# A change to a kernel

A Trainium2 kernel in raw Bass. Each change is traced through the code before it is run; then its result is given, and at the end why.

## The inputs

The reference program's inputs, by name, type and shape:

~~~text
L0_attn_x: float32 [4, 1024, 256]
L0_attn_Wq: float32 [256, 256]
L0_attn_Wk: float32 [256, 256]
L0_attn_Wv: float32 [256, 256]
L0_ffn_theta: float32 [256, 256]
L0_ffn_phi: float32 [256, 256]
L0_ffn_theta_noise: float32 [256, 256]
L0_ffn_phi_noise: float32 [256, 256]
L1_attn_w_qkv: float32 [3, 16, 16, 256]
L1_attn_w_o: float32 [256, 256]
L1_ffn_w1_w: float32 [1024, 256]
L1_ffn_w1_s: float32 [1024]
L1_ffn_w2_w: float32 [1024, 256]
L1_ffn_w2_s: float32 [1024]
L1_ffn_h1_w: float32 [1024, 1024]
L1_ffn_h1_s: float32 [1024]
L1_ffn_h2_w: float32 [1024, 1024]
L1_ffn_h2_s: float32 [1024]
L1_ffn_w3_w: float32 [256, 1024]
L1_ffn_w3_s: float32 [256]
~~~

## The kernel

This version passes the check below. Parts that the changes do not touch are left out, as marked.

~~~python
from contextlib import ExitStack
import concourse.bass as bass
import numpy as np
from concourse import mybir
B, S, D = 4, 1024, 256
HID = 1024
H, DK = 16, 16
P = 128
BANK = 512
KC = D // P
HC = HID // P
ST = S // P
HALF = 4
# ... lines 14 to 34 left out
G = 4
NST = 4
STEPS = [(c, j) for c in range(S // BANK) for j in range(4 * (c + 1))]
NS = len(STEPS)
LEAD = NS + 5
# ... lines 40 to 46 left out
GRP = 4
# ... lines 48 to 60 left out
    def wait_ge(self, sem, value):
        if value > self.met.get(sem.name, 0):
            self.met[sem.name] = value
            self.e.wait_ge(sem, value)
class Ring:
    def __init__(self, banks):
        self.banks, self.turn, self.holder, self.bank, self.before = list(banks), 0, {}, {}, {}
    def take(self, unit):
        b = self.banks[self.turn % len(self.banks)]
        self.turn += 1
# ... lines 71 to 79 stand in the diff
def order_first():
    out, outs = [], []
    pre = [[("stats1", b, h) for h in range(2)] for b in range(B)]
    out += [("stats1", 0, 0), ("stats1", 0, 1), ("weights1",), ("xload", 2), ("apply1", 0, 0), ("apply1", 0, 1),
            ("tr1", 0, 0, 0), ("tr1", 0, 0, 1), ("stats1", 1, 0), ("tr1", 0, 1, 0), ("tr1", 0, 1, 1)]
    def project(b):
        return ([("val1", b, t) for t in range(0, ST, 2)] + [("qk1", b, half, c) for half in range(2) for c in range(KC)])
    vals = project(0)[:ST // 2]
    out += vals[:1] + [("fold1", 0), ("fold1", 1)] + vals[1:] + project(0)[ST // 2:] + [("apply1", 1, 0)]
# ... lines 89 to 91 left out
    for b in range(B):
        side = [[] for _ in range(ST)]
        if b + 1 < B:
            n = b + 1
            p = project(n)
            side = [[("tr1", n, 0, 0), ("tr1", n, 0, 1), ("stats1", n, 1), p[4]], [p[5], ("apply1", n, 1)],
                    [("tr1", n, 1, 0), ("tr1", n, 1, 1)], [p[0]], [p[6]], [p[1], p[7]], [p[2]], [p[3]]]
        if b + 2 < B:
            side[ST - 2].append(("stats1", b + 2, 0))
            side[ST - 1].append(("apply1", b + 2, 0))
        for i in range(ST):
# ... lines 103 to 110 left out
            if n:
                out.append(("weigh1", pb, pi))
                if pi % HALF == HALF - 1:
                    outs += [("ostats1", pb, pi // HALF), None, ("oapply1", pb, pi // HALF)]
            if outs:
                if outs[0]:
                    out.append(outs[0])
                    if outs[0][0] == "oapply1":
                        out.append(("add1", *outs[0][1:]))
                outs = outs[1:]
            if trig:
                out.append(trig.pop(0))
                if not trig:
                    out += [("rload", loads.pop(0)), ("rload", loads.pop(0))]
            else:
                if rnd:
                    out.append(("weighed", rnd.pop(0)))
                    if loads:
                        out.append(("rload", loads.pop(0)))
    for n in rnd:
        out.append(("weighed", n))
        if loads:
            out.append(("rload", loads.pop(0)))
    out += [("rden1", B - 1, ST - 1), ("turn1", B - 1, ST - 1, 0), ("turn1", B - 1, ST - 1, 1), ("weigh1", B - 1, ST - 1)]
# ... lines 135 to 173 stand in the diff
        return [("load3", b, half), ("begin stats3", b, half), ("stats3", b, half), ("apply3", b, half, 0),
                ("apply3", b, half, 1), ("tr3", b, half, 0), ("tr3", b, half, 1)]
    def proj(b, half):
        return [("qk3", b, half, m, c) for m in range(2) for c in range(KC)] + [("val3", b, half, t) for t in (0, 2)]
    follow = {"tr3": "trsplit3", "qk3": "qksplit3", "unturn3": "attn3", "otr3": "otrsplit3", "putmax3": "sendmax3"}
    first = {"tr3": "trlo3", "qk3": "qklo3"}
    out, late = [("weights3",)], []
    def run(units):
        for u in units:
# ... lines 183 to 192 left out
    def at(steps, units):
        for step, unit in zip(steps, units, strict=True):
# ... lines 195 to 202 left out
    for b in range(B):
        s0, end = b * G * NS, (b + 1) * G * NS
# ... lines 205 to 208 left out
        second = (7, 4, 5, 6, 8, 9, 10, 13, 14) if b + 1 < B else (7, 4, 6, 5, 7, 8, 9, 12, 13)
        at([end + n for n in (-4, -4, -2, -1, 0, 1, 2, 5, 6, *second)], post)
# ... lines 211 to 217 left out
    for s in range(-LEAD, total + 18):
        step = []
        steps.append(step)
        products, units, ahead = [], [], divmod(s + LEAD, NS) if s + LEAD < total else None
        for pair in range(2):
            if ahead:
                i, k0, width = MAXBLOCKS[ahead[1]]
                products += [("score3", *ahead, pair, side) for side in range(2)]
                units.append(("max3", *ahead, pair))
            if 0 <= s < total:
                products += [("st3", s, pair, side) for side in range(2)]
        if 0 <= s < total and STEPS[s % NS][1] * P >= STEPS[s % NS][0] * BANK:
            units.append(("mask3", s))
        if 0 <= s - 2 < total:
            units.append(("pv3", s - 2))
        finish, late = late, []
        for u in products + finish + units + plan.get(s, []):
            step.append(u)
            if u[0] in follow:
                late.append((follow[u[0]], *u[1:]))
            if u[0] == "oapply3" and u[3]:
                step.append(("add3", *u[1:3]))
# ... lines 240 to 244 left out
def order_third_and_fourth():
    out, steps = order_third()
    for s in range(-LEAD, SPLIT):
        out += steps.pop(0)
# ... lines 249 to 255 left out
    for k in range(LEAD):
        out += steps.pop(0)
        out += gates.pop(0) if k else [("tr4", 0, 0), ("trlo4", 0, 0), ("tr4", 0, 1), ("trlo4", 0, 1)]
    out += sum(gates, [])
    rest = steps
    def ahead(n):
        return [[("stats4", n)], [("apply4", n)],
                [("tr4", n, 0), ("trlo4", n, 0), ("tr4", n, 1), ("trlo4", n, 1)], []]
    side = ahead(1)
    for layer in range(2):
        for half in range(2):
            for c in range(HC):
                if rest:
                    units = rest.pop(0)
                    out += units + [("h2load",)] * (("pv3", STEPS3 - 1) in units)
# ... lines 271 to 274 left out
            out += side.pop(0)
    out += [u for oc in range(GRP) for u in (("silu4", 1, oc), ("gate4", 1, oc))]
    for n in range(1, 2 * B):
# ... lines 278 to 281 left out
        outs = [("ostats4", n - 1), ("oapply4", n - 1), ("add4", n - 1)]
# ... lines 283 to 285 left out
        side = [side[0], side[1] + outs[:1], side[2] + outs[1:], []]
        for layer in range(2):
            for half in range(2):
                out.append(("dense4", n, layer, half))
                out += side.pop(0)
# ... lines 291 to 293 left out
    return out + [("ostats4", 2 * B - 1), ("oapply4", 2 * B - 1), ("add4", 2 * B - 1), ("done4",)]
def sandwich(nc, x_in, wq0, wk0, wv0, theta, phi, theta_n, phi_n, wqkvT, woT, w1T, w2T, h1T, h2T,
             w3T, s1, s2, sh1, sh2, s3, out):
    ctx = ExitStack()
    with ctx:
        orders = {"first": order_first(), "second": order_second(), "fourth": order_third_and_fourth()}
        count, at, of_kind = {}, {}, {}
        for name in orders:
            for unit in orders[name]:
                group = GROUPS.get(unit[0], unit[0])
                count[group] = count.get(group, 0) + 1
                at[(name, "end") if unit == ("end",) else unit] = count[group]
                of_kind.setdefault(unit[0], []).append(unit)
        hands_back = {"tr1": "dve", "fold1": "dve", "qk1": "dve", "val1": "dve", "centre": "dve", "turn1": "dve", "weigh1": "act",
                      "tr2": "dve trlo2", "tile2": "act", "tr3": "act", "qk3": "act", "val3": "act",
                      "st3": "act", "putmax3": "dve sendmax3", "unturn3": "dve attn3", "otr3": "act", "wo3": "act",
                      "max3": "dve", "keep3": "dve", "tr4": "all", "tsilu4": "dve", "silu4": "act", "gate4": "dve", "dense4": "act", "last4": "dve"}
# ... lines 311 to 315 left out
        for unit in orders["second"]:
            if unit[0] in hands_back:
                ring2.take(unit)
        for unit in orders["fourth"]:
# ... lines 320 to 331 left out
            elif unit[0] in ("tr4", "tsilu4", "silu4", "gate4", "last4"):
# ... lines 333 to 335 left out
        last_st3 = {s: max((("st3", s, *head) for head in HEADS), key=at.get) for s in range(B * G * NS)}
        def stacked(g):
            return sem(f"stacked {g % NST}"), 16 * 12 * (g // NST + 1 + (g % NST == 0))
        splits = [u for u in orders["fourth"] if u[0] in ("tr3", "qk3", "otr3") and (u[0] == "otr3" or u[1])]
        split_of = {"tr3": "trsplit3", "qk3": "qksplit3", "otr3": "otrsplit3"}
# ... lines 341 to 344 left out
        def split_done(kind, b, *unit):
            return done("pool", split_of[kind], b, *unit) if b else done("dve", {"tr3": "trlo3", "qk3": "qklo3"}[kind], b, *unit)
# ... lines 347 to 351 left out
        def done(engine, *unit):
            return sem(f"{engine} {GROUPS.get(unit[0], unit[0])}"), at[unit]
        def nth(engine, kind, n):
            if n >= 0 and kind in GROUPS:
                return done(engine, *of_kind[kind][n])
            return sem(f"{engine} {GROUPS.get(kind, kind)}"), max(n + 1, 0)
        def mark(engine, kind):
            return sem(f"{engine} {GROUPS.get(kind, kind)}"), 1
        def back(ring, unit):
# ... lines 361 to 364 left out
            if before[0] in ("tr3", "qk3") and before[1] == 0:
                engine = {"tr3": "dve trlo3", "qk3": "dve qklo3"}[before[0]]
            if engine == "all":
                engine = "dve trlo4" if fast_form["now"] else "act tr4"
            if before[0] == "dense4":
                return sem("act dense4"), GRP * (at[before[:-1]] - 1) + before[-1] + 1
            engine, _, kind = engine.partition(" ")
            return done(engine, *((kind,) + before[1:] if kind else before))
        class Tally:
# ... lines 374 to 378 left out
            def last(self):
# ... lines 380 to 390 left out
        moments = {way: [sb(ctx, f"{name}_{way}", [P, HALF, *more]) for name, more in
                         (("stat", [6]), ("mv", [2]), ("var", []), ("rstd", []), ("term", []))] for way in ("in", "out")}
# ... lines 393 to 400 left out
        with ExitStack() as ph:
            y1 = sb(ph, "y1", [P, 2, HALF, D])
            flat_y = y1[:, :, :, :].rearrange("p h t d -> p (h t d)")
            xT1 = [[sb(ph, f"xT0_{i}{k}", [P, KC, S], f32r) for k in ("hi", "lo")] for i in range(2)]
            qT = [[sb(ph, f"qT{i}_{k}", [P, KC, S], f32r) for k in ("hi", "lo")] for i in range(2)]
            wm = [sb(ph, f"wm_{k}", [P, KC, D], f32r) for k in ("hi", "lo")]
# ... lines 407 to 416 left out
        with ExitStack() as ph:
            rstd2 = sb(ph, "rstd2", [P, 2 * B, HALF])
            y2 = sb(ph, "y2", [P, 2, HALF, D])
# ... lines 420 to 490 left out
        def perform(order, does):
            for unit in orders[order]:
                if unit[0] in does:
                    does[unit[0]](*unit[1:])
        def barrier(e, w, name, *own):
            for wait in own:
                w.wait_ge(*wait)
            e.drain().then_inc(sem("layers"), 1)
            w.wait_ge(sem("layers"), 5 * at[(name, "end")])
# ... lines 500 to 515 left out
        def tensor(e):
# ... lines 517 to 525 left out
            def tr1(b, h, c):
# ... lines 527 to 529 left out
                w.wait_ge(*done("dve", "apply1", b, h))
# ... lines 531 to 533 left out
                m.then_inc(*mark("pe", "tr1"))
# ... lines 535 to 541 left out
            def qk1(b, h, c):
# ... lines 543 to 545 left out
                w.wait_ge(*done("dve", "tr1", b, h, 1))
                cols = slice(h * BANK, (h + 1) * BANK)
                mm3(psum[:, ring1.bank[u], :],
                    [((wm[0][:, k, c * P:(c + 1) * P], wm[1][:, k, c * P:(c + 1) * P]),
                      (X[0][:, k, cols], X[1][:, k, cols])) for k in range(KC)]).then_inc(*mark("pe", "qk1"))
            def val1(b, t):
# ... lines 552 to 555 left out
                w.wait_ge(*done("dve", "tr1", b, 1, 1))
# ... lines 557 to 561 left out
            def scores1(b, i):
# ... lines 563 to 566 left out
                w.wait_ge(*done("dve", "qk1", b, 1, 1))
# ... lines 568 to 600 left out
            perform("first", {"centre": centre, "tr1": tr1, "fold1": fold1, "qk1": qk1, "val1": val1, "scores1": scores1, "turn1": turn1, "weigh1": weigh1,
                              "end": lambda: barrier(e, w, "first")})
            def tr2(n, c):
# ... lines 604 to 608 left out
                m.then_inc(*mark("pe", "tr2"))
            def tile2(n, t):
                u = ("tile2", n, t)
                T, tok = xT2[n % 2], slice(t * P, (t + 1) * P)
                w.wait_ge(*back(ring2, u))
                w.wait_ge(*done("dve", "trlo2", n, 1))
                mm3(psum[:, ring2.bank[u], :], [((T[0][:, c, tok], T[1][:, c, tok]), (trig[0][:, c, :], trig[1][:, c, :]))
                                                for c in range(KC)]).then_inc(*mark("pe", "tile2"))
            def verdict():
                w.wait_ge(*done("dve", "verdict"))
                e.matmul(psum[0:1, 0, 0:1], cnt[:, :], one[:, :], start=True, stop=True).then_inc(*mark("pe", "verdict"))
            perform("second", {"tr2": tr2, "tile2": tile2, "verdict": verdict, "end": lambda: barrier(e, w, "second")})
            def tr3(b, h, c):
# ... lines 622 to 629 left out
                m.then_inc(*mark("pe", "tr3"))
            def qk3(b, h, m, c):
                u = ("qk3", b, h, m, c)
                w.wait_ge(*done("dve", "weights3"))
                w.wait_ge(*back(ring3, u))
                w.wait_ge(*split_done("tr3", b, h, 1))
                o = m * D + c * P
                mm3(psum[:, ring3.bank[u], :], [((wa[0][:, k, o:o + P], wa[1][:, k, o:o + P]), (xT3[0][:, k, :], xT3[1][:, k, :]))
                                                for k in range(KC)]).then_inc(*mark("pe", "qk3"))
            def val3(b, h, t):
                u = ("val3", b, h, t)
                w.wait_ge(*back(ring3, u))
                w.wait_ge(*split_done("tr3", b, h, 1))
# ... lines 643 to 647 left out
            def begin3():
                w.wait_ge(*done("dve", "trlo3", 0, 1, 1))
# ... lines 650 to 706 left out
            def wo3(b, h, t):
                u = ("wo3", b, h, t)
                w.wait_ge(*back(ring3, u))
                w.wait_ge(*done("pool", "otrsplit3", b, h, t))
# ... lines 711 to 715 left out
            thirds = {"tr3": tr3, "qk3": qk3, "val3": val3, "begin3": begin3, "score3": score3, "putmax3": putmax3, "st3": st3,
                      "pv3": pv3, "unturn3": unturn3, "otr3": otr3, "wo3": wo3}
            def fourth(f):
                split = "dve trlo4" if f.fast else "act tr4"
                def ready4(*unit):
                    engine, _, kind = split.partition(" ")
                    return done(engine, kind, *unit)
                def tr4(n, c):
                    u = ("tr4", n, c)
# ... lines 725 to 728 left out
                    m.then_inc(*mark("pe", "tr4"))
                def gated(kind, name, n, oc):
                    u = (kind, n, oc)
                    w.wait_ge(sem(f"load {name}"), 16)
                    w.wait_ge(*back(ring4, u))
                    bank, cols, last = ring4.bank[u], slice(oc * P, (oc + 1) * P), (KC - 1, len(f.parts) - 1)
                    for c in range(KC):
                        w.wait_ge(*ready4(n, c))
                        for k, xT in enumerate(f.xT):
                            m = e.matmul(psum[:, bank, :], f.W[name][:, c, cols], xT[n % 2][:, c, :], start=(c, k) == (0, 0),
                                         stop=(c, k) == last)
                    m.then_inc(*mark("pe", kind))
                def hidden(i, n, layer, c):
                    kind = ("gate4", "dense4", "dense4")[layer]
                    if kind == "gate4":
# ... lines 744 to 746 left out
                    if f.fast:
                        return nth("dve", f"{kind} lo", nr)
                    return nth("dve", "gate4", nr) if kind == "gate4" else nth("act", "dense4", nr)
                def part4(n, layer, half, c):
                    i, name = (n + layer) % 2, ("h1", "h2")[layer]
                    w.wait_ge(sem(f"load {name}"), 16)
                    ocs, last = range(half * GRP, (half + 1) * GRP), (HC - 1, len(f.parts) - 1)
                    w.wait_ge(*hidden(i, n, layer, c))
                    for q, oc in enumerate(ocs):
# ... lines 756 to 758 left out
                        for k, h in enumerate(f.hid[i]):
                            m = e.matmul(psum[:, ring4.bank[u], :], f.W[name][:, c, oc * P:(oc + 1) * P], h[:, c, :],
                                         start=(c, k) == (0, 0), stop=(c, k) == last)
# ... lines 762 to 766 left out
                def last4(n, t):
                    u = ("last4", n, t)
                    i, tok, last = n % 2, slice(t * P, (t + 1) * P), (HC - 1, len(f.parts) - 1)
                    w.wait_ge(sem("load w3"), 16)
                    w.wait_ge(*back(ring4, u))
                    for c in range(HC):
                        w.wait_ge(*hidden(i, n, 2, c))
                        for k, h in enumerate(f.hid[i]):
                            m = e.matmul(psum[:, ring4.bank[u], 0:D], h[:, c, tok], f.W["w3"][:, c, :], start=(c, k) == (0, 0),
                                         stop=(c, k) == last)
                    m.then_inc(*mark("pe", "last4"))
                perform("fourth", {**thirds, "tr4": tr4, "silu4": lambda n, oc: gated("silu4", "w1", n, oc), "part4": part4,
# ... lines 779 to 781 left out
        def scalar(e):
# ... lines 783 to 788 left out
            def tr1(b, h, c):
                w.wait_ge(*done("pe", "tr1", b, h, c))
                if b > 1:
                    w.wait_ge(*done("pe", "scores1", b - 2, ST - 1))
                e.activation(xT1[b % 2][0][:, c, h * BANK:(h + 1) * BANK], psum[:, ring1.bank["tr1", b, h, c], :],
                             ACT.Copy).then_inc(*mark("act", "tr1"))
# ... lines 795 to 797 left out
            def qk1(b, h, c):
                w.wait_ge(*done("pe", "qk1", b, h, c))
                if b > 1:
                    w.wait_ge(*done("pe", "scores1", b - 2, ST - 1))
                e.activation(qT[b % 2][0][:, c, h * BANK:(h + 1) * BANK], psum[:, ring1.bank["qk1", b, h, c], :],
                             ACT.Copy).then_inc(*mark("act", "qk1"))
# ... lines 804 to 826 left out
            def weigh1(b, i):
# ... lines 828 to 830 left out
                if b:
                    w.wait_ge(*done("pool", "add1", b - 1, half))
# ... lines 833 to 849 left out
                             accum_out=changed[:, n:n + 1]).then_inc(*mark("act", "weighed"))
            perform("first", {"weights1": weights1, "tr1": tr1, "fold1": fold1, "qk1": qk1, "val1": val1, "exps1": exps1, "turn1": turn1,
                              "weigh1": weigh1, "sines": sines, "waves": waves, "weighed": weighed,
                              "end": lambda: barrier(e, w, "first")})
            def tr2(n, c):
                w.wait_ge(*done("pe", "tr2", n, c))
                if n > 1:
                    w.wait_ge(*done("pe", "tile2", n - 2, HALF - 1))
                e.activation(xT2[n % 2][0][:, c, :], psum[:, ring2.bank["tr2", n, c], :], ACT.Copy).then_inc(*mark("act", "tr2"))
# ... lines 859 to 871 stand in the diff
                def part(n):
                    w.wait_ge(*done("dve began", kind, n))
                    e.activation(var[:, :], mv[:, :, 1], ACT.Sqrt, bias=eps[:, :]).then_inc(*mark("act", kind))
                return part
            def stats2t():
                w.wait_ge(*done("dve began", "stats2t"))
                e.activation(moments["in"][2][:, :], moments["in"][1][:, :, 1], ACT.Sqrt,
# ... lines 879 to 885 stand in the diff
            perform("second", {"tr2": tr2, "tile2": tile2, "root2": root2, "stats2": std("in", "stats2"),
                               "ostats2": std("out", "ostats2"), "stats2t": stats2t, "oapply2": oapply2,
                               "end": lambda: barrier(e, w, "second")})
            def weights3():
                for name, hi, raw in (("wqkv", wa[0], raw_wa), ("wo", wo[0], raw_wo)):
                    w.wait_ge(sem(f"load {name}"), 16)
                    e.activation(hi[:, :, :], raw, ACT.Copy).then_inc(*mark("act", "weights3"))
            def tr3(b, h, c):
                bank = ring3.bank["tr3", b, h, c]
                w.wait_ge(*done("pe", "tr3", b, h, c))
                if b:
                    dst, free = raw_of(("tr3", b, h, c))
# ... lines 898 to 902 left out
                e.activation(dst, psum[:, bank, :], ACT.Copy).then_inc(*mark("act", "tr3"))
            def qk3(b, h, m, c):
                w.wait_ge(*done("pe", "qk3", b, h, m, c))
                if b:
                    dst, free = raw_of(("qk3", b, h, m, c))
# ... lines 908 to 910 left out
                e.activation(dst, psum[:, ring3.bank["qk3", b, h, m, c], :], ACT.Copy).then_inc(*mark("act", "qk3"))
# ... lines 912 to 952 left out
            thirds = {"weights3": weights3, "tr3": tr3, "qk3": qk3, "val3": val3, "stack3": stack3,
                      "putmax3": putmax3, "st3": st3, "otr3": otr3, "wo3": wo3}
            def fourth(f):
# ... lines 956 to 962 left out
                def tr4(n, c):
                    w.wait_ge(*done("pe", "tr4", n, c))
                    if n == 1:
                        w.wait_ge(*done("pool", "add3", B - 1, 1))
                    if n > 1:
                        w.wait_ge(*done("pe", "gate4", n - 2, HC - 1))
                    e.activation(f.xT[0][n % 2][:, c, :], psum[:, ring4.bank["tr4", n, c], :], ACT.Copy).then_inc(*mark("act", "tr4"))
# ... lines 970 to 1009 left out
                perform("fourth", {**thirds, "tr4": tr4, "tsilu4": tsilu4, "silu4": silu4, "gate4": lambda n, oc: n and split4(n, oc),
# ... lines 1011 to 1013 left out
        for unit in orders["fourth"]:
            if unit[0] == "gate4":
                raw_turns.append(("gate4 lo", unit[1] * HC + unit[2]))
            elif unit[0] == "dense4":
                raw_turns += [("dense4 lo", (2 * unit[1] + unit[2]) * HC + unit[3] * GRP + q) for q in range(GRP)]
# ... lines 1019 to 1031 left out
        def vector(e):
            w, own = Waits(e), Tally("dve own")
            def moments_of(way, src, tiles=range(HALF)):
                stat, mv = moments[way][:2]
# ... lines 1036 to 1042 left out
                    if t < HALF - 1:
                        m.then_inc(*own.up())
                return m
            def guess(way, kind):
                _, mv, var, rstd, term = moments[way]
                w.wait_ge(*own.last())
                e.tensor_scalar(var[:, :], mv[:, :, 1], EPS, None, ALU.add).then_inc(*own.up())
                w.wait_ge(*own.last())
                e.tensor_scalar(term[:, :].bitcast(i32), var[:, :].bitcast(i32), 1, None, ALU.logical_shift_right).then_inc(*own.up())
# ... lines 1052 to 1060 stand in the diff
            def normalise(way, src, dst, tiles=range(HALF)):
                _, mv, _, rstd, _ = moments[way]
                for t in tiles:
                    m = e.tensor_scalar(dst(t), src(t), mv[:, t, 0:1], rstd[:, t:t + 1], ALU.subtract, ALU.mult)
                return m
            def low(kind, dst, src, hi):
                return e.tensor_tensor(dst, src, plain(hi), ALU.subtract).then_inc(*mark("dve", kind))
            def x_tiles(b, h):
                t0 = b * ST + HALF * h
                return lambda t: x[:, t0 + t, :]
            def stats1(b, h):
                way = "out" if (b, h) == (0, 1) else "in"
                w.wait_ge(sem(f"half {2 * b + h}"), 16)
                if (b, h) == (1, 0):
                    w.wait_ge(*done("dve", "apply1", 0, 0))
                elif (b, h) > (1, 0):
                    w.wait_ge(*done("dve", "apply1", *((b, 0) if h else (b - 1, 1))))
                moments_of(way, x_tiles(b, h)).then_inc(*own.up())
                guess(way, "stats1")
            def apply1(b, h):
                apart = (b, h) == (0, 1)
                way, dst = ("out", spare1) if apart else ("in", shared)
                w.wait_ge(*done("pool", "stats1", b, h))
                if not apart and b:
                    w.wait_ge(*done("pe", "tr1", *((b, 0) if h else (b - 1, 1) if b > 1 else (0, 0)), 1))
                normalise(way, x_tiles(b, h), lambda t: dst[:, t, :]).then_inc(*mark("dve", "apply1"))
# ... lines 1087 to 1092 left out
            def tr1(b, h, c):
                w.wait_ge(*done("act", "tr1", b, h, c))
                cols = slice(h * BANK, (h + 1) * BANK)
                low("tr1", xT1[b % 2][1][:, c, cols], psum[:, ring1.bank["tr1", b, h, c], :], xT1[b % 2][0][:, c, cols])
# ... lines 1097 to 1099 left out
            def qk1(b, h, c):
                w.wait_ge(*done("act", "qk1", b, h, c))
                cols, T = slice(h * BANK, (h + 1) * BANK), qT[b % 2]
                low("qk1", T[1][:, c, cols], psum[:, ring1.bank["qk1", b, h, c], :], T[0][:, c, cols])
# ... lines 1104 to 1108 left out
            def scores1(b, i):
# ... lines 1110 to 1115 left out
                w.wait_ge(*own.last())
                e.tensor_scalar(nb[:, k:k + 1], mx[:, k:k + 1], -SC0, None, ALU.mult).then_inc(*mark("dve", "scores1"))
            def rden1(b, i):
# ... lines 1119 to 1122 left out
                e.reciprocal(rden[:, k:k + 1], den[:, k:k + 1]).then_inc(*mark("dve", "rden1"))
# ... lines 1124 to 1128 left out
            def ostats1(b, h):
                w.wait_ge(*done("act", "weigh1", b, HALF * h + HALF - 1))
                w.wait_ge(*(done("dve", "oapply1", *((b, 0) if h else (b - 1, 1))) if (b, h) != (0, 0) else done("dve", "apply1", 0, 1)))
# ... lines 1132 to 1136 left out
            def trig_part(n, k):
                ang = angles[n]
                quarter, shift = (0.25, float(np.pi / 2)) if n == 0 else (0.0, 0.0)
                w.wait_ge(sem("load trig"), 32 * (n + 1))
                if k == 0:
                    e.tensor_tensor(ang, ang, noise, ALU.add).then_inc(*own.up())
                    w.wait_ge(*own.last())
                    e.tensor_scalar(turns, ang, 1 / TWO_PI, quarter, ALU.mult, ALU.add).then_inc(*own.up())
                    w.wait_ge(*own.last())
                    m = e.tensor_scalar(turns, turns, ROUND, None, ALU.add)
                elif k == 1:
                    w.wait_ge(*done("dve", "trig", n, 0))
                    e.tensor_scalar(turns, turns, -ROUND, None, ALU.add).then_inc(*own.up())
                    w.wait_ge(*own.last())
                    e.scalar_tensor_tensor(ang, turns, -C1, ang, ALU.mult, ALU.add).then_inc(*own.up())
                    w.wait_ge(*own.last())
                    m = e.scalar_tensor_tensor(ang, turns, -C2, ang, ALU.mult, ALU.add)
                else:
                    w.wait_ge(*done("dve", "trig", n, 1))
                    e.scalar_tensor_tensor(ang, turns, -C3, ang, ALU.mult, ALU.add).then_inc(*own.up())
                    w.wait_ge(*own.last())
                    e.tensor_scalar(ang, ang, shift, PI_BELOW, ALU.add, ALU.min).then_inc(*own.up())
                    w.wait_ge(*own.last())
                    m = e.tensor_scalar(ang, ang, -PI_BELOW, None, ALU.max)
                m.then_inc(*mark("dve", "trig"))
            def centre():
                w.wait_ge(*done("pe", "centre"))
                for n, ang in enumerate(angles):
                    a = ang.rearrange("p (c d) -> p c d", c=KC)
                    shift = psum[:, ring1.bank["centre",], n * D:(n + 1) * D].unsqueeze(1).to_broadcast([P, KC, D])
                    m = e.tensor_tensor(a, a, shift, ALU.add)
                m.then_inc(*mark("dve", "centre"))
            def waves():
                for n, ang in enumerate(angles):
                    w.wait_ge(*nth("act", "waves", n))
                    m = e.tensor_tensor(trig[1][:, :, n * D:(n + 1) * D], ang.rearrange("p (c d) -> p c d", c=KC),
                                        plain(trig[0][:, :, n * D:(n + 1) * D]), ALU.subtract)
                m.then_inc(*mark("dve", "waves"))
            perform("first", {"stats1": stats1, "apply1": apply1, "centre": centre, "weights1": weights1,
                              "tr1": tr1, "fold1": fold1, "qk1": qk1, "val1": val1, "scores1": scores1, "rden1": rden1, "turn1": turn1,
                              "ostats1": ostats1, "oapply1": oapply1, "trig": trig_part, "waves": waves, "end": lambda: barrier(e, w, "first")})
# ... lines 1178 to 1192 stand in the diff
            def trlo2(n, c):
                w.wait_ge(*done("act", "tr2", n, c))
                low("trlo2", xT2[n % 2][1][:, c, :], psum[:, ring2.bank["tr2", n, c], :], xT2[n % 2][0][:, c, :])
            def power2(n, t):
                w.wait_ge(*done("act", "tile2", n, t))
                if n > 1:
                    w.wait_ge(*done("act", "root2", n - 2))
                e.tensor_tensor(pw[:, n % 2, t, :], sq[:, t % 2, 0:D], sq[:, t % 2, D:2 * D], ALU.add).then_inc(*mark("dve", "power2"))
            def ostats2(n):
                w.wait_ge(*done("act", "root2", n))
# ... lines 1203 to 1216 stand in the diff
                    w.wait_ge(*nth("act", "weights3", n))
                    e.tensor_tensor(parts[1][:, :, :], raw, plain(parts[0][:, :, :]), ALU.subtract).then_inc(*own.up())
                e.memset(later[:, 0:BANK - P], 0.0).then_inc(*own.up())
                e.tensor_copy(later[:, BANK - P:], tri16[:, :]).then_inc(*own.up())
                w.wait_ge(*own.last())
                e.nop().then_inc(*mark("dve", "weights3"))
            def source3(b, h):
                return ("out", xr[:, :, :]) if (b, h) == (0, 1) else ("in", shared)
            def begin_stats3(b, h):
                way, buf = source3(b, h)
# ... lines 1227 to 1229 left out
                moments_of(way, lambda t: buf[:, t, :], range(2))
            def stats3(b, h):
                way, buf = source3(b, h)
                moments_of(way, lambda t: buf[:, t, :], range(2, 4)).then_inc(*own.up())
                guess(way, "stats3")
            def apply3(b, h, part):
                way, buf = source3(b, h)
                w.wait_ge(*done("pool", "stats3", b, h))
                normalise(way, lambda t: buf[:, t, :], lambda t: buf[:, t, :],
                          range(2 * part, 2 * part + 2)).then_inc(*mark("dve", "apply3"))
            def trlo3(b, h, c):
                w.wait_ge(*done("act", "tr3", b, h, c))
                low("trlo3", xT3[1][:, c, :], psum[:, ring3.bank["tr3", b, h, c], :], xT3[0][:, c, :])
            def qklo3(b, h, m, c):
                w.wait_ge(*done("act", "qk3", b, h, m, c))
                cols = slice(h * BANK, (h + 1) * BANK)
                low("qklo3", nat[m][1][:, c, cols], psum[:, ring3.bank["qk3", b, h, m, c], :], nat[m][0][:, c, cols])
            def max3(g, n, pair):
# ... lines 1248 to 1252 left out
                else:
                    w.wait_ge(*done("dve", "weights3"))
                    w.wait_ge(*nth("dve", "max3", at["max3", g, n, pair] - 3))
                    for side in range(2):
                        w.wait_ge(*done("pe", "score3", g, n, pair, side))
                        m = e.tensor_tensor_reduce(masked[:, 2 * pair + side, 0:width], psum[:, bank + side, 0:width], later[:, BANK - width:], 1.0,
                                                   LEAST, ALU.add, ALU.max, mxs[:, g % 2, k0 // BANK, side, pair, i:i + 1])
# ... lines 1260 to 1274 left out
            def attn3(g, c):
# ... lines 1276 to 1279 left out
                e.reciprocal(rd, src[:, :, :, DK]).then_inc(*own.up())
                w.wait_ge(*own.last())
                if b:
                    w.wait_ge(*nth("pool", "add3", 2 * (b - 1) + c))
# ... lines 1284 to 1311 left out
            thirds = {"weights3": weights3, "begin stats3": begin_stats3, "stats3": stats3, "apply3": apply3, "trlo3": trlo3,
# ... lines 1313 to 1315 left out
            def fourth(f):
# ... lines 1317 to 1322 left out
                def apply4(n):
                    w.wait_ge(*done("pool", "stats4", n))
                    w.wait_ge(*done("pe", "tr4", n - 1, 1))
                    normalise("in", lambda t: f.xa[n % NXA][:, t, :], lambda t: shared[:, t, :]).then_inc(*mark("dve", "apply4"))
                def trlo4(n, c):
                    if f.fast:
                        w.wait_ge(*done("act", "tr4", n, c))
                        low("trlo4", f.xT[1][n % 2][:, c, :], psum[:, ring4.bank["tr4", n, c], :], f.xT[0][n % 2][:, c, :])
                def scales4():
                    w.wait_ge(sem("load scales"), 16 * 5)
                    e.tensor_scalar(f.sc["s1/2"][:, :], f.sc["s1"][:, :], 0.5, None, ALU.mult).then_inc(*own.up())
                    w.wait_ge(*own.last())
                    e.tensor_tensor(f.sc["s2 s1/2"][:, :], f.sc["s1/2"][:, :], f.sc["s2"][:, :], ALU.mult).then_inc(*mark("dve", "scales4"))
                def tsilu4(n, oc):
                    t, bank = f.sil[:, oc % 2, :], ring4.bank["tsilu4", n, oc]
                    w.wait_ge(*done("act", "tsilu4", n, oc))
                    e.scalar_tensor_tensor(t, t, 1.0, psum[:, bank, :], ALU.add, ALU.mult).then_inc(*mark("dve", "tsilu4"))
# ... lines 1340 to 1355 left out
                def split4(n, oc):
                    if f.fast:
                        k, H = raw_turns.index(("gate4 lo", n * HC + oc)) % 2, f.hid[n % 2]
                        w.wait_ge(*done("act", "gate4", n, oc))
                        low("gate4 lo", H[1][:, oc, :], f.raw[:, k, :], H[0][:, oc, :])
                def dense4(n, layer, half):
                    if not f.fast:
                        return
                    for q in range(GRP):
# ... lines 1365 to 1368 left out
                        low("dense4 lo", H[1][:, oc, :], f.raw[:, k, :], H[0][:, oc, :])
                def last4(n, t):
                    w.wait_ge(*done("pe", "last4", n, t))
                    if n:
                        w.wait_ge(*done("pool", "add4", n - 1))
# ... lines 1374 to 1383 left out
                perform("fourth", {**thirds, "scales4": scales4, "tsilu4": tsilu4, "split4": split4, "stats4": stats4, "apply4": apply4, "trlo4": trlo4, "gate4": gate4, "dense4": dense4, "last4": last4,
# ... lines 1385 to 1390 left out
        def gpsimd(e):
# ... lines 1392 to 1400 left out
            def newton(way, kind, ready):
                _, _, var, rstd, term = moments[way]
                w.wait_ge(*ready)
                for n in range(3):
                    e.tensor_tensor(term[:, :], rstd[:, :], rstd[:, :], ALU.mult).then_inc(*own.up())
                    w.wait_ge(*own.last())
                    e.tensor_tensor(term[:, :], term[:, :], var[:, :], ALU.mult).then_inc(*own.up())
                    w.wait_ge(*own.last())
                    e.tensor_scalar(term[:, :], term[:, :], -0.5, 1.5, ALU.mult, ALU.add).then_inc(*own.up())
                    w.wait_ge(*own.last())
                    m = e.tensor_tensor(rstd[:, :], rstd[:, :], term[:, :], ALU.mult)
                    if n < 2:
                        m.then_inc(*own.up())
                        w.wait_ge(*own.last())
                m.then_inc(*mark("pool", kind))
            def add(kind, dst, y, *ready):
                for r in ready:
                    w.wait_ge(*r)
                e.tensor_tensor(dst, dst, y, ALU.add).then_inc(*mark("pool", kind))
            def add1(b, h):
                t0 = b * ST + HALF * h
                add("add1", x[:, t0:t0 + HALF, :], y1[:, h, :, :], done("dve", "oapply1", b, h))
# ... lines 1423 to 1431 stand in the diff
                    e.memset(t, value).then_inc(*mark("pool", "const3"))
            def stats3(b, h):
                newton("out" if (b, h) == (0, 1) else "in", "stats3", done("dve", "stats3", b, h))
            def ostats3(b, h):
                newton("out", "ostats3", done("dve", "ostats3", b, h))
            def split(kind, hi, lo, raw, ready):
                w.wait_ge(*ready)
                e.tensor_copy(hi, raw).then_inc(*own.up())
                w.wait_ge(*own.last())
                e.tensor_tensor(lo, raw, plain(hi), ALU.subtract).then_inc(*mark("pool", kind))
            def trsplit3(b, h, c):
                w.wait_ge(*done("pe", "val3", *((b, 0) if h else (b - 1, 1)), 2))
                split("trsplit3", xT3[0][:, c, :], xT3[1][:, c, :], raw_of(("tr3", b, h, c))[0], done("act", "tr3", b, h, c))
            def qksplit3(b, h, m, c):
# ... lines 1446 to 1448 left out
                split("qksplit3", nat[m][0][:, c, cols], nat[m][1][:, c, cols], raw_of(("qk3", b, h, m, c))[0],
                      done("act", "qk3", b, h, m, c))
            def otrsplit3(b, h, t):
                w.wait_ge(*nth("pe", "wo3", at["wo3", b, h, t] - 2))
                split("otrsplit3", aT[0][:, :, :].rearrange("p c t -> p (c t)"), aT[1][:, :, :].rearrange("p c t -> p (c t)"),
# ... lines 1454 to 1467 left out
            def add3(b, h):
                add("add3", xr[:, :, :], y3[:, h, :, :], done("dve", "oapply3", b, h, 1), (sem("load xr"), 16 * (2 * b + h + 2)))
            thirds = {"weights3": weights3, "stats3": stats3, "ostats3": ostats3, "mask3": mask3, "trsplit3": trsplit3,
                      "qksplit3": qksplit3, "otrsplit3": otrsplit3, "sendmax3": sendmax3, "add3": add3,
                      "stats3t": lambda: newton("in", "stats3t", done("dve", "stats3t"))}
            def fourth(f):
                def add4(n):
                    add("add4", f.xa[n % NXA][:, :, :], f.y[:, :, :], done("dve", "oapply4", n),
                        (sem(f"load xa{n % NXA}"), 16 * (n // NXA + 1)))
                perform("fourth", {**thirds, **(weight_loads(e, w, f) if f.fast else {}), "stats4": lambda n: newton("in", "stats4", done("dve", "stats4", n)),
                                   "ostats4": lambda n: newton("out", "ostats4", done("dve", "ostats4", n)), "add4": add4})
            flag_branch(e, w, [own], fourth)
        def sync(e):
# ... lines 1481 to 1488 left out
            def trigload(n):
                w.wait_ge(*done("pe", "tr1", 0, 1, 1))
# ... lines 1491 to 1496 left out
                w.wait_ge(*done("dve", "waves"))
                if n > 1:
                    w.wait_ge(*done("act", "weighed", n - 2))
                e.dma_start(pieces1[n % 2].rearrange("p (c n) -> p c n", c=chunks),
                            rows(weights[name])[:, c:c + chunks, :]).then_inc(sem(f"rload {n % 2}"), 16)
            def xloads(n):
                for k in range(n, 2 * B):
                    xload(k)
# ... lines 1505 to 1511 stand in the diff
                e.dma_start(shared, half_of(xs, 0, 0)).then_inc(sem("load shared2"), 16)
            perform("second", {"add2": add2, "load2t": load2t,
                               "end": lambda: barrier(e, w, "second", *[(sem(f"half {n}"), 32) for n in range(2 * B)])})
            def weights3():
                e.dma_start(raw_wa, rows(wqkvT)).then_inc(sem("load wqkv"), 16)
                e.dma_start(raw_wo, rows(woT)).then_inc(sem("load wo"), 16)
            def load3(b, h):
                if (b, h) == (0, 1):
                    e.dma_start(xr[:, :, :], half_of(xs, b, h)).then_inc(sem("load xr"), 16)
                elif (b, h) != (0, 0):
                    w.wait_ge(*done("pe", "tr3", *((b, 0) if h else (b - 1, 1) if b > 1 else (0, 0)), 1))
                    e.dma_start(shared, half_of(xs, b, h)).then_inc(sem("load shared3"), 16)
            def stack3(g, half):
                w.wait_ge(*split_done("qk3", g // G, 1 if half is None else half, 1, 1))
# ... lines 1526 to 1532 left out
            def oload3(b, h):
                if (b, h) == (0, 0):
                    w.wait_ge(*done("pe", "tr3", 0, 1, 1))
# ... lines 1536 to 1538 left out
            def add3(b, h):
                w.wait_ge(*done("pool", "add3", b, h))
                e.dma_start(half_of(xs, b, h), xr[:, :, :]).then_inc(sem(f"half {2 * b + h}"), 16)
            def load3t():
                w.wait_ge(sem("half 0"), 48)
                w.wait_ge(*done("pe", "tr3", B - 1, 1, 1))
                e.dma_start(shared, half_of(xs, 0, 0)).then_inc(sem("load shared3"), 16)
            thirds = {"weights3": weights3, "load3": load3, "stack3": stack3, "oload3": oload3, "add3": add3, "load3t": load3t}
            def fourth(f):
# ... lines 1548 to 1562 left out
                def add4(n):
                    w.wait_ge(*done("pool", "add4", n))
# ... lines 1565 to 1568 left out
                perform("fourth", {**thirds, **({} if f.fast else weight_loads(e, w, f)), "xload4": xload4, "add4": add4, "done4": done4, "wload4": wload4})
# ... lines 1570 to 1576 left out
def kernel(**inputs):
# ... lines 1578 to 1593 left out
    for name, v in laid.items():
        v = np.ascontiguousarray(v)
        arrays[f"in_{name}"] = v
        args.append(nc.dram_tensor(f"in_{name}", v.shape, mybir.dt.from_np(v.dtype), kind="ExternalInput").ap())
    args.append(nc.dram_tensor("out_x", (B, S, D), f32, kind="ExternalOutput").ap())
# ... lines 1599 to 1601 left out
~~~

## The check

Each version is built for the chip and then run in the instruction-level simulator with its race detector on. The run must end, and the outputs must be finite and agree with the reference within bounds. A version can fail by a data race, a semaphore race, a deadlock, NaN or inf, wrong values, a read of memory that it has not written, or a refusal by the build. The simulator fills memory that was never written with NaN and refuses most reads of bytes that still belong to an earlier tile. The race detector takes semaphore waits and drains, with what follows from them, as order. Queue order serves between TensorE's matmuls and transposes, except in the row-tile case below; on another engine it does not order a compute instruction's write after an earlier compute instruction's read, whatever the distance. It also counts as data races, when nothing orders them, two engines on one PSUM bank and 32-partition quadrant, reads included; two matmuls from different row tiles of one tiling mode into one bank and quadrant; and two Pool instructions in which different Q7 cores both read or both write the same 16 partitions, the cores being counted from each operand's start partition. A wait on an engine's compute instruction covers its earlier compute instructions. Most reads of SBUF or PSUM bytes last written under another tensor's name are refused, padding included.

## Change 1, to the kernel above

~~~diff
--- before.py
+++ after.py
@@ -71,9 +71,9 @@
         self.bank[unit], self.before[unit], self.holder[b] = b, self.holder.get(b), unit
 GROUPS = {kind: group for group, kinds in (
     ("moments", "stats1 ostats1 stats3 ostats3 stats3t stats4 ostats4"),
-    ("moments2", "stats2 stats2t ostats2"),
+    ("moments2", "stats2 stats2t ostats2"), ("inverse2", "inv2 oinv2"),
     ("applied", "apply1 oapply1 apply2t apply3 oapply3 apply3t apply4 oapply4"),
-    ("added", "add1 add2 add3 add4"), ("tr", "tr1 tr2 tr3 tr4"), ("tr lo", "trlo2 trlo3 trlo4"), ("split", "trsplit3 qksplit3 otrsplit3"), ("qk", "qk1 qk3"),
+    ("added", "add1 add3 add4"), ("tr", "tr1 tr2 tr3 tr4"), ("tr lo", "trlo2 trlo3 trlo4"), ("split", "trsplit3 qksplit3 otrsplit3"), ("qk", "qk1 qk3"),
     ("val", "val1 val3")) for kind in kinds.split()}
 PIECES = [(name, c, n) for name, chunks, n in (("w1", KC, 1), ("w2", KC, 1), ("h1", HC, 1), ("h2", HC, 1), ("w3", HC, HC // 2))
           for c in range(0, chunks, n)]
@@ -135,39 +135,25 @@
     outs += [("ostats1", B - 1, 1), ("oapply1", B - 1, 1), ("add1", B - 1, 1)]
     return out + [u for u in outs if u] + [("end",)]
 def order_second():
-    out, outs, late = [], [], []
-    def settle():
-        for u in late:
-            out.append(u)
-            if u[0] == "power2" and u[2] == HALF - 1:
-                out.append(("root2", u[1]))
-                outs.extend([("ostats2", u[1]), ("oapply2", u[1])])
-        late.clear()
+    out = []
     def tr(n, c):
-        out.append(("tr2", n, c))
-        late.append(("trlo2", n, c))
-    tr(0, 0)
-    settle()
-    tr(0, 1)
-    settle()
-    out += [("stats2", 0), ("stats2", 1)]
+        return [("tr2", n, c), ("trlo2", n, c)] if n < 2 * B else []
+    def quarter(t, ready, last):
+        units = [[("stats2", ready)], [("inv2", ready)], [], []][t] if ready < 2 * B else []
+        if last >= 0:
+            units = [[("root2", last)], [("ostats2", last)], [("oinv2", last)], [("oapply2", last), ("add2", last)]][t] + units
+        return units
+    out += tr(0, 0) + tr(0, 1) + [("stats2", 0), ("inv2", 0), ("stats2", 1), ("inv2", 1)]
     for n in range(2 * B):
         for t in range(HALF):
-            out.append(("tile2", n, t))
-            late.append(("power2", n, t))
-            if t == 1 and n + 2 < 2 * B:
-                out.append(("stats2", n + 2))
-            if t in (0, 2) and outs:
-                out.append(outs.pop(0))
-                if out[-1][0] == "oapply2":
-                    out.append(("add2", out[-1][1]))
-            settle()
+            out += [("tile2", n, t)] + [("trlo2", n + 1, t - 1)] * (t in (1, 2) and n + 1 < 2 * B) + [("power2", n, t)]
+            out += quarter(t, n + 2, n - 1)
             if t < 2 and n + 1 < 2 * B:
-                tr(n + 1, t)
+                out.append(("tr2", n + 1, t))
             if n == 2 * B - 1 and t in (0, 1, 3):
                 out.append((("load2t", "stats2t", None, "apply2t")[t],))
-    settle()
-    out += outs + [("add2", 2 * B - 1)]
+    for t in range(HALF):
+        out += quarter(t, 2 * B, 2 * B - 1)
     return out + [("verdict",), ("end",)]
 def order_third():
     def pre(b, half):
@@ -859,13 +845,13 @@
             def tile2(n, t):
                 w.wait_ge(*done("pe", "tile2", n, t))
                 w.wait_ge(*nth("dve", "power2", n * HALF + t - 2))
-                w.wait_ge(*done("dve", "stats2", n))
+                w.wait_ge(*done("dve", "inv2", n))
                 e.activation(sq[:, t % 2, :], psum[:, ring2.bank["tile2", n, t], :], ACT.Square,
                              scale=rstd2[:, n, t:t + 1]).then_inc(*mark("act", "tile2"))
             def root2(n):
                 w.wait_ge(*done("dve", "power2", n, HALF - 1))
                 if n > 1:
-                    w.wait_ge(*done("pool", "add2", n - 2))
+                    w.wait_ge(*done("dve", "add2", n - 2))
                 e.activation(y2[:, n % 2, :, :], pw[:, n % 2, :, :], ACT.Sqrt).then_inc(*mark("act", "root2"))
             def std(way, kind):
                 mv, var = moments[way][1:3]
@@ -879,7 +865,7 @@
                              bias=eps[:, :]).then_inc(*mark("act", "stats2t"))
             def oapply2(n):
                 rstd, term = moments["out"][3:]
-                w.wait_ge(*done("dve", "ostats2", n))
+                w.wait_ge(*done("dve", "oinv2", n))
                 for t in range(HALF):
                     m = e.activation(y2[:, n % 2, t, :], y2[:, n % 2, t, :], ACT.Identity, bias=term[:, t:t + 1], scale=rstd[:, t:t + 1])
                 m.then_inc(*mark("act", "oapply2"))
@@ -1052,9 +1038,9 @@
                 w.wait_ge(*own.last())
                 e.tensor_scalar(rstd[:, :].bitcast(i32), term[:, :].bitcast(i32), -1.0, RSQRT_GUESS, ALU.mult,
                                 ALU.add).then_inc(*mark("dve", kind))
-            def inverse(way, kind, *key):
+            def inverse(way, rooted, kind, *key):
                 _, mv, var, rstd, term = moments[way]
-                w.wait_ge(*done("act", kind, *key))
+                w.wait_ge(*done("act", rooted, *key))
                 e.reciprocal(rstd[:, :], var[:, :]).then_inc(*own.up())
                 w.wait_ge(*own.last())
                 e.scalar_tensor_tensor(term[:, :], mv[:, :, 0], -1.0, rstd[:, :], ALU.mult, ALU.mult).then_inc(*mark("dve", kind))
@@ -1178,15 +1164,16 @@
             def half_tiles(n):
                 return lambda t: x[:, n * HALF + t, :]
             def stats2(n):
-                w.wait_ge(*done("dve", "stats2", n - 1) if n else done("dve", "apply1", B - 1, 1))
+                w.wait_ge(*done("dve", "inv2", n - 1) if n else done("dve", "apply1", B - 1, 1))
                 moments_of("in", half_tiles(n)).then_inc(*mark("dve began", "stats2"))
+            def inv2(n):
                 w.wait_ge(*done("act", "stats2", n))
-                e.reciprocal(rstd2[:, n, :], moments["in"][2][:, :]).then_inc(*mark("dve", "stats2"))
+                e.reciprocal(rstd2[:, n, :], moments["in"][2][:, :]).then_inc(*mark("dve", "inv2"))
             def stats2t():
                 w.wait_ge(sem("load shared2"), 16)
-                w.wait_ge(*done("dve", "stats2", 2 * B - 1))
+                w.wait_ge(*done("dve", "inv2", 2 * B - 1))
                 moments_of("in", lambda t: shared[:, t, :]).then_inc(*mark("dve began", "stats2t"))
-                inverse("in", "stats2t")
+                inverse("in", "stats2t", "stats2t")
             def apply2t():
                 w.wait_ge(*done("dve", "stats2t"))
                 normalise("in", lambda t: shared[:, t, :], lambda t: shared[:, t, :]).then_inc(*mark("dve", "apply2t"))
@@ -1203,14 +1190,19 @@
                 if n:
                     w.wait_ge(*done("act", "oapply2", n - 1))
                 moments_of("out", lambda t: y2[:, n % 2, t, :]).then_inc(*mark("dve began", "ostats2"))
-                inverse("out", "ostats2", n)
+            def oinv2(n):
+                inverse("out", "ostats2", "oinv2", n)
+            def add2(n):
+                w.wait_ge(*done("act", "oapply2", n))
+                rows_ = x[:, n * HALF:(n + 1) * HALF, :]
+                e.tensor_tensor(rows_, rows_, y2[:, n % 2, :, :], ALU.add).then_inc(*mark("dve", "add2"))
             def verdict():
                 w.wait_ge(*done("act", "weighed", len(PIECES) - 1))
                 e.tensor_reduce(cnt[:, :], changed[:, :], AX.X, ALU.add).then_inc(*mark("dve", "verdict"))
                 w.wait_ge(*done("pe", "verdict"))
                 e.tensor_scalar(flag[:, :], psum[0:1, 0, 0:1], 0.0, None, ALU.is_gt).then_inc(*mark("dve", "flag"))
-            perform("second", {"stats2": stats2, "stats2t": stats2t, "apply2t": apply2t, "trlo2": trlo2,
-                               "power2": power2, "ostats2": ostats2,
+            perform("second", {"stats2": stats2, "inv2": inv2, "stats2t": stats2t, "apply2t": apply2t, "trlo2": trlo2,
+                               "power2": power2, "ostats2": ostats2, "oinv2": oinv2, "add2": add2,
                                "verdict": verdict, "end": lambda: barrier(e, w, "second")})
             def weights3():
                 for n, (parts, raw) in enumerate(((wa, raw_wa), (wo, raw_wo))):
@@ -1423,9 +1415,7 @@
             perform("first", {"stats1": lambda b, h: newton("out" if (b, h) == (0, 1) else "in", "stats1", done("dve", "stats1", b, h)),
                               "ostats1": lambda b, h: newton("out", "ostats1", done("dve", "ostats1", b, h)), "add1": add1,
                               "end": lambda: barrier(e, w, "first")})
-            def add2(n):
-                add("add2", x[:, n * HALF:(n + 1) * HALF, :], y2[:, n % 2, :, :], done("act", "oapply2", n))
-            perform("second", {"add2": add2, "end": lambda: barrier(e, w, "second")})
+            perform("second", {"end": lambda: barrier(e, w, "second")})
             def weights3():
                 for t, value in ((Ks[0][:, :, :].bitcast(f32), 1.0), (va[0][:, :, :], 1.0), (va[1][:, :, :], 1.0),
                                  (Ks[1][:, :, :].bitcast(f32), 1.0), (Ks[2][:, :, :].bitcast(f32), 1.0), (Ks[3][:, :, :].bitcast(f32), 1.0)):
@@ -1505,7 +1495,7 @@
             perform("first", {"weights1": weights1, "xload": xloads, "trigload": trigload,
                               "rload": rload, "end": lambda: barrier(e, w, "first")})
             def add2(n):
-                w.wait_ge(*done("pool", "add2", n))
+                w.wait_ge(*done("dve", "add2", n))
                 e.dma_start(half_of(xs, *divmod(n, 2)), x[:, n * HALF:(n + 1) * HALF, :]).then_inc(sem(f"half {n}"), 16)
             def load2t():
                 w.wait_ge(sem("half 0"), 32)
~~~

### Trace

1. Diff inventory, in order.
 - GROUPS: adds group `inverse2` (`inv2`, `oinv2`) and takes `add2` out of `added`. `moments2` keeps `stats2 stats2t ostats2`.
 - `order_second`: new sequence with `quarter`; `trlo2` is deferred, and `inv2` and `oinv2` become units.
 - scalar: `tile2` waits on `inv2`, `root2` on "dve add2", `oapply2` on `oinv2`.
 - `inverse`: new parameter `rooted`; it waits on act `rooted` and marks `kind`.
 - vector: `stats2` is split and `inv2` added; `stats2t` calls `inverse("in", "stats2t", "stats2t")`; `oinv2` is split off `ostats2`; `add2` moves to Vector.
 - gpsimd: loses `add2`.
 - sync: `add2` waits on "dve add2".

2. Semaphore arithmetic. `at[unit]` is the unit's position within its group over all orders, and `done(engine, unit)` waits on "engine group" for that position. An engine that waits this way must therefore mark every member of the group that precedes the unit.

3. Group `added`, on Pool. add1 has 8 units. With add2 removed, `at["add3",...]` starts at 9. Pool marks add1 8 times and then add3, so the counts agree. "dve add2" runs 1 to 8, marked by Vector `add2`. Sync and `root2` both name "dve". Consistent.

4. Group `inverse2`, on Vector. `inv2(n)` marks `mark("dve", "inv2")`. `oinv2(n)` calls `inverse("out", "ostats2", "oinv2", n)`, which marks "dve inverse2". All 16 units are marked in order, so the waits of `tile2` and `oapply2` can be met.

5. Order of early trips.
 - Start: tr2/trlo2 for n=0, then stats2 0, inv2 0, stats2 1, inv2 1.
 - n=0, t=0: tile2, power2(0,0), stats2(2), tr2(1,0).
 - n=0, t=1: tile2, trlo2(1,0), power2, inv2(2), tr2(1,1).
 - n=0, t=2: tile2, trlo2(1,1), power2.
 Does Vector block Scalar here? Scalar runs tile2(0,0), stats2(2), tr2(1,0), tile2(0,1), and Vector's power2(0,0) and began-stats2(2) precede trlo2(1,0). Each wait points to an earlier unit, so there is no cycle in the printed part. The size of ring2 is in left-out lines.

6. Middle trip n=3. t=0 has root2(2), stats2(5). t=1 has ostats2(2), inv2(5). t=2 has oinv2(2). t=3 has oapply2(2), add2(2). root2(3), in trip 4, writes `y2[:, 1]` and waits on dve add2(1), which was emitted in trip 2. Met.

7. Does `add2` on Vector race with reads of x half n? stats2(n) read it, and the Vector unit inv2(n) waits on act stats2(n), which waited on the began mark. The path to act oapply2(n) passes oinv2, ostats2, root2, power2(n,3), act tile2(n,3) and pe tile2(n,3), and Tensor's tr2(n) lies before those. The add waits on act oapply2(n). Ordered. Operands are SBUF fp32, which Vector may read and write.

8. Is the "out" statistics buffer safe after the split? oinv2(n) reads mv and var. ostats2(n+1) waits on act oapply2(n), which waited on dve oinv2(n), and only then overwrites mv. Scalar writes var again only after began ostats2(n+1). For the "in" set, stats2(n) waits on inv2(n-1), and inv2 waited on act stats2(n-1). Closed by `w.wait_ge(*done("dve", "inv2", n - 1)`.

9. `pw` and `sq`. power2(n) waits on root2(n-2), which is emitted in trip n-1. act tile2 waits on power2 two units back. trlo2(n+1) follows act tr2(n+1), which waits on pe tile2(n-1,3) before buffer parity is reused. All ordered.

10. Group `moments2`, three semaphores.
 - "dve began moments2": marked by stats2, ostats2 and stats2t, every member.
 - "act moments2": marked by `std` for both kinds and by stats2t, every member.
 - "dve moments2": previously stats2 ended with `mark("dve", "stats2")` and ostats2 ended in `inverse("out", "ostats2", n)`, so all members marked it. After the change stats2 marks only "dve began", ostats2 likewise, and the finishing marks go to "dve inverse2". The one printed instruction left that marks "dve moments2" is the last one of `inverse("in", "stats2t", "stats2t")`.

11. Does anything still wait on "dve moments2"? `apply2t` keeps `w.wait_ge(*done("dve", "stats2t"))`, which the diff shows as context. Value: in trip n=7, t=1, `quarter` emits ostats2(6) and then stats2t is appended. The group holds 8 stats2, then ostats2 for 0 to 6 (7 units), then stats2t, so `at[("stats2t",)]` = 8 + 7 + 1 = 16.

12. Value reached: 1, from stats2t. Later group members are ostats2(7), which marks only "began". Could the `Waits` cache skip the wait? It skips only if Vector already waited on that semaphore for 16 or more, and no printed Vector line does. Could stats2t itself block sooner? It waits on "load shared2", inv2(7) and act stats2t; load2t's half 0 sum comes from add2(0), long finished. So it completes and leaves the count at 1.

13. Consequence. Vector stops at apply2t (n=7, t=3) waiting for 16. quarter(3, 9, 6) put oapply2(6) and add2(6) before it, so those complete, but ostats2(7), oinv2(7), add2(7) and `verdict` lie behind it. Scalar stops at ostats2(7), and the barrier needs 5 drains that never arrive.

14. Remaining places. Pool's second phase is only the barrier, which is sound. Sync's add2(7) waits for the stuck Vector, a result of the same fault.

15. Weighing. The handover and buffer reuse of the new units are ordered in the printed lines. The count of "dve moments2" is one increment against a required 16, certain on every schedule. The forecast is a hang near the end of the second phase, with no earlier race found.

Verdict before the run: it deadlocks (chance of passing: 3 in 100).

### Result

The version deadlocked.

~~~text
DeadlockException: Deadlock detected!
simulate(): machine quiescent with 26 timeline(s) still parked — deadlock:
  core 0 I-17314: parked on SemWait { wait: SyncWait { sync_type: semaphore, id: 189, ant_name: Some("dve_began_moments2"), wait_mode: sem_ge_imm, wait_value: Some(17), wait_reg: None }, receive_overhead_ns: 8 }
  core 0 I-1759: parked on SemWait { wait: SyncWait { sync_type: semaphore, id: 125, ant_name: Some("dve_verdict"), wait_mode: sem_ge_imm, wait_value: Some(1), wait_reg: None }, receive_overhead_ns: 29 }
  core 0 I-24099: parked on SemWait { wait: SyncWait { sync_type: semaphore, id: 220, ant_name: Some("dve_moments2"), wait_mode: sem_ge_imm, wait_value: Some(16), wait_reg: None }, receive_overhead_ns: 7 }
[cut]
~~~

## Trying a fix

Steps 10 to 12 found this fault: I-24099 is Vector's `apply2t` asking "dve moments2" for 16 when `stats2t` makes its only increment. I-17314's 17 is Scalar's `ostats2(7)` (8 + 8 + 1), and I-1759 is Tensor's `verdict`, both held behind it. The message is cut.

~~~diff
--- before.py
+++ after.py
@@ -1176,5 +1176,5 @@
                 inverse("in", "stats2t", "stats2t")
             def apply2t():
-                w.wait_ge(*done("dve", "stats2t"))
+                w.wait_ge(*mark("dve", "stats2t"))
                 normalise("in", lambda t: shared[:, t, :], lambda t: shared[:, t, :]).then_inc(*mark("dve", "apply2t"))
             def trlo2(n, c):
~~~

`mark` returns the same semaphore with the value 1, which is exactly what the last instruction of `inverse` in `stats2t` supplies, and no other printed line marks or awaits "dve moments2". No semaphore or order changes. `ostats2(7)`, `add2(7)` and the barrier can then follow. What remains is a race that the hang hid, in the deferred `trlo2`, the moved `add2` or left-out lines; the printed waits order these, so a pass is likely. Chance of passing: 88 in 100.

The patched version passed the check.

The pass confirms the count: with 1 required, `apply2t` gets past its wait, and no race or wrong value shows behind it. The patched version was not run on a chip. The patch cures the fault: the wait now asks for the one increment that follows `stats2t`'s last write. It gives up no overlap and no part of the change, but the literal 1 holds only while no unit before `stats2t` marks "dve moments2".

## Why change 1 failed

The rule that decides is in `done`: it asks for the unit's position in its whole group, whichever members still mark that engine's semaphore. Before the change, Vector's `stats2` and `ostats2` each ended with a mark in `moments2`, so position and count agreed and the wait of `apply2t` was met.

A chip would be harmed too: by the code no instruction supplies the missing 15 increments. The Trainium skill's page "Debugging Trainium Hangs" lists an unsatisfiable semaphore wait as a cause of hangs (not run).

The trace in hindsight. The forecast was right. Steps 10 to 12 decided it, and step 13 placed the Scalar stop at `ostats2(7)` correctly.

Step 13 is false in one phrase: "the barrier needs 5 drains that never arrive". Pool's second phase holds only `end`, so its drain arrives. Four are missing, and "layers" would stand at 6 of the 10 required. Step 2 also words the rule loosely: the engine that must mark every earlier member is the one named in `done`, not the one that waits. Steps 10 to 12 apply it correctly.

Step 5 left the size of ring2 open on left-out lines. The patched version keeps the order of the units unchanged and passed, so ring2 held no deadlock.

To carry over. When a unit's completing increment moves to another group's semaphore, recount each remaining wait on the old semaphore: a position counted over the whole group is reached only if the increments that can come before the wait add up to it, as they do when every earlier member and the unit itself each mark it once on that engine.
